# A change to a kernel

A Trainium2 kernel in raw Bass. Each change is traced through the code before it is run; then its result is given, and at the end why.

## The inputs

From the reference program:

~~~python
kernel_name = 'mk_prb_d1_jaxref_r4_1d2902'
_drawn_inputs = setup_inputs
def setup_inputs(seed: int=0):
    np.random.seed(seed)
    _w = jnp.asarray
    def _L0_attn_setup():
        import jax, jax.numpy as jnp
        import numpy as np
        import math
        H = 512
        NH = 16
        HD = H // NH
        THETA = 10000.0
        def rotate_half(x):
            x1, x2 = (x[..., :HD // 2], x[..., HD // 2:])
            return jnp.concatenate((-x2, x1), axis=-1)
        def rope_tables(seq_len, dtype):
            inv_freq = 1.0 / THETA ** (np.arange(0, HD, 2, dtype=np.float32) / HD)
            t = np.arange(seq_len, dtype=np.float32)
            freqs = np.einsum('i,j->ij', t, inv_freq)
            emb = np.concatenate((freqs, freqs), axis=-1)
            return (jnp.asarray(np.cos(emb), dtype), jnp.asarray(np.sin(emb), dtype))
        key = jax.random.key(seed)
        ks = jax.random.split(key, 5)
        B, S = (2, 512)
        scale = 1.0 / math.sqrt(H)
        return {'hidden_states': jax.random.normal(ks[0], (B, S, H), jnp.float32), 'Wq': jax.random.normal(ks[1], (H, H), jnp.float32) * scale, 'Wk': jax.random.normal(ks[2], (H, H), jnp.float32) * scale, 'Wv': jax.random.normal(ks[3], (H, H), jnp.float32) * scale, 'Wo': jax.random.normal(ks[4], (H, H), jnp.float32) * scale}
    _L0_attn_in = _L0_attn_setup()
    def _L0_ffn_setup():
        import jax, jax.numpy as jnp
        import numpy as np
        E = 64
        K = 4
        H = 512
        I = 384
        C = 64
        B, S = (1, 512)
        key = jax.random.key(seed)
        ks = jax.random.split(key, 8)
        sh = 1.0 / np.sqrt(H).astype(np.float32)
        si = 1.0 / np.sqrt(I).astype(np.float32)
        return {'x': jax.random.normal(ks[0], (B, S, H), jnp.float32), 'w_router': jax.random.normal(ks[1], (E, H), jnp.float32) * sh, 'w_gate': jax.random.normal(ks[2], (E, H, I), jnp.float32) * sh, 'w_up': jax.random.normal(ks[3], (E, H, I), jnp.float32) * sh, 'w_down': jax.random.normal(ks[4], (E, I, H), jnp.float32) * si, 'w_sh_gate': jax.random.normal(ks[5], (H, I), jnp.float32) * sh, 'w_sh_up': jax.random.normal(ks[6], (H, I), jnp.float32) * sh, 'w_sh_down': jax.random.normal(ks[7], (I, H), jnp.float32) * si}
    _L0_ffn_in = _L0_ffn_setup()
    _d = {'L0_attn_hidden_states': _L0_attn_in['hidden_states'], 'L0_attn_Wq': _L0_attn_in['Wq'], 'L0_attn_Wk': _L0_attn_in['Wk'], 'L0_attn_Wv': _L0_attn_in['Wv'], 'L0_attn_Wo': _L0_attn_in['Wo'], 'L0_ffn_w_router': _L0_ffn_in['w_router'], 'L0_ffn_w_gate': _L0_ffn_in['w_gate'], 'L0_ffn_w_up': _L0_ffn_in['w_up'], 'L0_ffn_w_down': _L0_ffn_in['w_down'], 'L0_ffn_w_sh_gate': _L0_ffn_in['w_sh_gate'], 'L0_ffn_w_sh_up': _L0_ffn_in['w_sh_up'], 'L0_ffn_w_sh_down': _L0_ffn_in['w_sh_down']}
    _x0 = _d['L0_attn_hidden_states']
    _d['L0_attn_hidden_states'] = jax.random.normal(jax.random.fold_in(jax.random.key(seed), 1), (8, 512, 512), dtype=_x0.dtype)
    del _x0
    return _d
def setup_inputs(seed=0):
    import zlib
    import numpy as np
    out = dict(_drawn_inputs(seed))
    spreads = {}
    factors = {}
    for name, (base, spread) in spreads.items():
        noise = np.random.default_rng([zlib.crc32(name.encode()), seed]).standard_normal(out[name].shape)
        drawn = base * np.exp(spread * noise) if base else spread * noise
        out[name] = jnp.asarray(drawn.astype(out[name].dtype))
    for name, factor in factors.items():
        out[name] = (out[name] * factor).astype(out[name].dtype)
    return out
~~~

## The kernel

This version passes the check below. Parts that the changes do not touch are left out, as marked.

~~~python
from contextlib import ExitStack
import numpy as np
import concourse.bass as bass
from concourse import mybir
ALU = mybir.AluOpType
ACT = mybir.ActivationFunctionType
AX_X = mybir.AxisListType.X
F32 = mybir.dt.float32
F32R = mybir.dt.float32r
BF16 = mybir.dt.bfloat16
U32 = mybir.dt.uint32
START = 1
FIRST = 16
P = 128
B, S, H = 8, 512, 512
NH, HD = 16, 32
E, TOPK, CAP, I = 64, 4, 64, 384
T = B * S
NT = S // P
KC = H // P
IC = I // P
NG = NH * HD // P
GH = NH // NG
PAIRS = E // 2 // B
assert PAIRS == NG
SCALE = HD ** -0.5
EPS = 1e-5
SPLIT = 3 * HD
SHIFT = SPLIT + 2
KOFF = (0, 512, 1024, 896)
PW = 1280
def split_weights(nc, act, dve, stage, parts, loaded, loads, hi_done, lo_done, n, who):
    src = stage[:, 0:parts[0].shape[1] * parts[0].shape[2]].rearrange("p (a b) -> p a b", b=parts[0].shape[2])
    if who == "act":
        act.wait_ge(loaded, loads)
        nc.scalar.activation(parts[0], src, ACT.Copy).then_inc(hi_done, 1)
    else:
        dve.wait_ge(loaded, loads)
        dve.wait_ge(hi_done, n + 1)
        nc.vector.tensor_tensor(parts[1], src, parts[0].bitcast(F32), ALU.subtract).then_inc(lo_done, 1)
def three_products(nc, out, left, right, chunks):
    last = None
    terms = [(c, a, b) for c in chunks for a, b in ((0, 0), (0, 1), (1, 0))]
    for m, (c, a, b) in enumerate(terms):
        last = nc.tensor.matmul(out, left(a, c), right(b, c), start=(m == 0), stop=(m == len(terms) - 1))
    return last
def build(nc, d):
    with ExitStack() as whole:
        def sbw(name, shape, dt=F32):
            return whole.enter_context(nc.sbuf_tensor(name, shape, dt))
        ident = sbw("ident", [P, P])
        w_parts = [sbw(f"w_{'hl'[a]}", [P, 4, KC, H], F32R) for a in range(2)]
        stage_one(nc, d, ident, w_parts)
        stage_two(nc, d, ident, w_parts)
def stage_one(nc, d, ident, w_parts):
    with ExitStack() as ctx:
        def sb(name, shape, dt=F32):
            return ctx.enter_context(nc.sbuf_tensor(name, shape, dt))
        def sem(name):
            return ctx.enter_context(nc.semaphore(name))
        counts = []
        def count(name):
            counts.append(sem(name))
            return counts[-1]
        def banks(name, n):
            return [ctx.enter_context(nc.psum_tensor(f"{name}{j}", [P, 512], F32)) for j in range(n)]
        tp, gt, up, yb = banks("tp", 2), banks("gt", 2), banks("up", 2), banks("yb", 2)
        stage = sb("stage", [P, KC * H])
        sg = [sb(f"sg_{a}", [P, KC, I], F32R) for a in "hl"]
        su = [sb(f"su_{a}", [P, KC, I], F32R) for a in "hl"]
        sd = [sb(f"sd_{a}", [P, IC, H], F32R) for a in "hl"]
        wr = [sb(f"wr_{a}", [P, KC, P], F32R) for a in "hl"]
        x_in = sb("x_in", [P, 2, NT, H])
        xn = sb("xn", [P, NT, H])
        xT = [sb(f"xT_{a}", [P, KC, S], F32R) for a in "hl"]
        h = sb("h", [P, 2, S])
        hT = [sb(f"hT_{a}", [P, IC, S], F32R) for a in "hl"]
        y_out = sb("y_out", [P, 2, H])
        stat = sb("stat", [P, NT, 6])
        mv = sb("mv", [P, NT, 2])
        veps = sb("veps", [P, NT])
        rstd = sb("rstd", [P, NT])
        neg_half = sb("neg_half", [P, NT])
        idle = sb("idle", [P, 1])
        pool_idle = sb("pool_idle", [P, 1])
        lgT = sb("lgT", [P, S])
        lg = sb("lg", [P, NT, E])
        top = sb("top", [P, NT, 8])
# ... lines 89 to 98 left out
        before = sb("before", [P, E])
# ... lines 100 to 102 left out
        ones_b = sb("ones_b", [P, P], BF16)
# ... lines 104 to 109 left out
        entry = sb("entry", [P, 2, NT * TOPK, 2])
        const_in = sem("const_in")
        init_done = sem("init_done")
        w_loaded = sem("w_loaded")
        w_hi, w_lo = sem("w_hi"), sem("w_lo")
        x_loaded = [count(f"x_loaded{u}") for u in range(2)]
        x_free = [count(f"x_free{u}") for u in range(2)]
        dv = count("dv")
        var_ready, rstd_ready, pool_const = count("var_ready"), count("rstd_ready"), sem("pool_const")
        xn_ready, xn_stored = count("xn_ready"), count("xn_stored")
        tp_full, logits_read, rank_read = count("tp_full"), count("logits_read"), count("rank_read")
        xT_hi, xT_lo = count("xT_hi"), count("xT_lo")
        lgT_ready, ex_in, ex_ready = count("lgT_ready"), count("ex_in"), count("ex_ready")
        gu_full = count("gu_full")
        tanh_ready, h_ready, hT_hi, hT_lo = count("tanh_ready"), count("h_ready"), count("hT_hi"), count("hT_lo")
        y_full = count("y_full")
        y_ready, y_stored = count("y_ready"), [count(f"y_stored{u}") for u in range(2)]
        chosen_ready = count("chosen_ready")
        entry_ready, entry_done = count("entry_ready"), [sem(f"entry_done{u}") for u in range(2)]
        xv = d["x"].rearrange("(n t p) c -> n p t c", t=NT, p=P)
        xnv = d["xn_rows"][0:T, :].rearrange("(n t p) c -> n p t c", t=NT, p=P)
        ov = d["out"][0:T, :].rearrange("(n t p) c -> n t p c", t=NT, p=P)
        weights = [(d["sh_gate"].rearrange("(k p) i -> p k i", p=P), sg, I),
                   (d["sh_up"].rearrange("(k p) i -> p k i", p=P), su, I),
                   (d["sh_down"].rearrange("(k p) i -> p k i", p=P), sd, H),
                   (d["wrT2"].rearrange("(k p) i -> p k i", p=P), wr, P)]
        weights += [(d["wT"][j].rearrange("(k p) o -> p k o", p=P), [w[:, j] for w in w_parts], H)
                    for j in range(4)]
        NW = len(weights)
        CONSTS = [(ident, "ident"), (iota_e, "iota_e"), (lower, "lower"), (tok, "tok0"), (spill, "spill0")]
        TP_LOGITS_T, TP_LOGITS, TP_RANK, TP_N = KC, KC + 1, KC + 2, KC + 3
        def tp_use(i, u, k):
            m = TP_N * u + k
            return m % 2, START + 2 * TP_N * i + m + 1
        def tp_released(n, k):
            read, value = [(logits_read, n), (rank_read, n), (xT_lo, KC * n + 1), (xT_lo, KC * n + 2),
                           (xT_lo, KC * n + 3), (xT_lo, KC * n + 4), (lgT_ready, n + 1)][k]
            return read, START + value
        def both(body, eng):
            with eng.Fori(0, B // 2) as i:
                for u in range(2):
                    body(i, u)
        block = ctx.enter_context(nc.Block())
        @block.sync
        def _(sp):
            for s in counts:
                sp.sem_inc(s, START)
            for t, name in CONSTS:
                sp.dma_start(t[:], d[name]).then_inc(const_in, 16)
            sp.dma_start(d["out"][T:T + CAP, :], d["zeros"]).then_inc(init_done, 16)
            for n, (src, parts, width) in enumerate(weights):
                if n:
                    sp.wait_ge(w_hi, n)
                    sp.wait_ge(w_lo, n)
                chunks = src.shape[1]
                sp.dma_start(stage[:, 0:chunks * width].rearrange("p (k n) -> p k n", k=chunks), src)\
                    .then_inc(w_loaded, 16)
            def sequence(i, u):
                n = 2 * i + u
                sp.wait_ge(x_free[u], START + i)
                sp.dma_start(x_in[:, u], xv[bass.ds(n, 1)].rearrange("o p t c -> p (o t) c"))\
                    .then_inc(x_loaded[u], 16)
                sp.wait_ge(xn_ready, START + n + 1)
                sp.dma_start(xnv[bass.ds(n, 1)].rearrange("o p t c -> p (o t) c"), xn[:]).then_inc(xn_stored, 16)
                for t in range(NT):
                    sp.wait_ge(y_ready, START + NT * n + t + 1)
                    sp.dma_start(ov[bass.ds(n, 1), t].rearrange("o p c -> p (o c)"), y_out[:, t % 2])\
                        .then_inc(y_stored[t % 2], 16)
            both(sequence, sp)
            sp.wait_ge(init_done, 16)
            sp.wait_ge(xn_stored, START + 16 * B)
            for u in range(2):
                sp.wait_ge(y_stored[u], START + 16 * B * NT // 2)
        @block.gpsimd
        def _(pool):
            nc.gpsimd.memset(neg_half[:], -0.5).then_inc(pool_const, 1)
            nc.gpsimd.dma_start(d["slots"][0:E * CAP, :], d["slots0"]).then_inc(entry_done[0], FIRST)
            nc.gpsimd.dma_start(d["xn_rows"][T:T + CAP, :], d["zeros"]).then_inc(entry_done[1], FIRST)
            pool.wait_ge(pool_const, 1)
            for u in range(2):
                pool.wait_ge(entry_done[u], FIRST)
            def sequence(i, u):
                n = 2 * i + u
                pool.wait_ge(var_ready, START + n + 1)
                nc.gpsimd.tensor_tensor(rstd[:], veps[:], neg_half[:], ALU.pow).then_inc(rstd_ready, 1)
                pool.wait_ge(entry_ready, START + n + 1)
                nc.gpsimd.tensor_tensor(pool_idle[:], neg_half[:, 0:1], neg_half[:, 1:2], ALU.add)
                for k in range(NT * TOPK):
                    nc.gpsimd.indirect_dma_start(
                        out=d["slots"], out_offset=bass.IndirectOffsetOnAxis(ap=row_u[:, u, k:k + 1], axis=0),
                        in_=entry[:, u, k, :], in_offset=None).then_inc(entry_done[u], 16)
            both(sequence, pool)
            for u in range(2):
                pool.wait_ge(entry_done[u], FIRST + 16 * NT * TOPK * B // 2)
        @block.scalar
        def _(act):
            for n, (src, parts, width) in enumerate(weights):
                split_weights(nc, act, None, stage, [parts[0][:], parts[1][:]], w_loaded, 16 * (n + 1),
                              w_hi, w_lo, n, "act")
            def sequence(i, u):
                n = 2 * i + u
                act.wait_ge(gu_full, START + IC * n)
                for k in range(KC):
                    b, full = tp_use(i, u, k)
                    act.wait_ge(tp_full, full)
                    nc.scalar.activation(xT[0][:, k], tp[b][:], ACT.Copy).then_inc(xT_hi, 1)
                b, full = tp_use(i, u, TP_LOGITS_T)
                act.wait_ge(tp_full, full)
                nc.scalar.activation(lgT[:], tp[b][:], ACT.Copy).then_inc(lgT_ready, 1)
                for c in range(IC):
                    m = IC * u + c
                    act.wait_ge(gu_full, START + 2 * IC * i + m + 1)
                    act.wait_ge(hT_lo, START + 2 * IC * i + max(m - 1, 0))
                    nc.scalar.activation(h[:, m % 2], gt[m % 2][:], ACT.Tanh, scale=0.5).then_inc(tanh_ready, 1)
                    act.wait_ge(h_ready, START + 2 * IC * i + m + 1)
                    if c == 0:
                        act.wait_ge(y_full, START + NT * n)
                    nc.scalar.activation(hT[0][:, c], h[:, m % 2], ACT.Copy).then_inc(hT_hi, 1)
                    if c == 1:
                        act.wait_ge(ex_in, START + n + 1)
                        nc.scalar.activation(ex[:], ex[:], ACT.Exp).then_inc(ex_ready, 1)
            both(sequence, act)
        @block.vector
        def _(dve):
            dve.wait_ge(const_in, 16 * len(CONSTS))
            nc.vector.memset(before[:], 0.0)
            nc.vector.memset(before_b[:], 0.0)
            nc.vector.memset(ones_b[:], 1.0)
            nc.vector.tensor_copy(lower_b[:], lower[:]).then_inc(chosen_ready, 1)
            for n, (src, parts, width) in enumerate(weights):
                split_weights(nc, None, dve, stage, [parts[0][:], parts[1][:]], w_loaded, 16 * (n + 1),
                              w_hi, w_lo, n, "dve")
            CHAIN = 22
            def sequence(i, u):
                n = 2 * i + u
                links = [0]
                def link(ins):
                    links[0] += 1
                    ins.then_inc(dv, 1)
                    dve.wait_ge(dv, START + CHAIN * n + links[0])
                def apart():
                    nc.vector.memset(idle[:], 0.0)
                dve.wait_ge(x_loaded[u], START + 16 * (i + 1))
                for t in range(NT):
                    last = nc.vector.bn_stats(stat[:, t], x_in[:, u, t])
                link(last)
                apart()
                for t in range(NT):
                    last = nc.vector.bn_aggr(mv[:, t], stat[:, t])
                link(last)
                nc.vector.tensor_scalar(veps[:], mv[:, :, 1], EPS, None, ALU.add).then_inc(var_ready, 1)
                dve.wait_ge(rstd_ready, START + n + 1)
                dve.wait_ge(xn_stored, START + 16 * n)
                dve.wait_ge(xT_lo, START + KC * n)
                for t in range(NT):
                    last = nc.vector.tensor_scalar(xn[:, t], x_in[:, u, t], mv[:, t, 0:1], rstd[:, t:t + 1],
                                                   ALU.subtract, ALU.mult)
                last.then_inc(xn_ready, 1)
                for k in range(KC):
                    b, full = tp_use(i, u, k)
                    dve.wait_ge(xT_hi, START + KC * n + k + 1)
                    nc.vector.tensor_tensor(xT[1][:, k], tp[b][:], xT[0][:, k].bitcast(F32), ALU.subtract)\
                        .then_inc(xT_lo, 1)
                def gate(c):
                    m = IC * u + c
                    dve.wait_ge(tanh_ready, START + 2 * IC * i + m + 1)
                    hb = h[:, m % 2]
                    link(nc.vector.scalar_tensor_tensor(out=hb, in0=hb, scalar=1.0, in1=gt[m % 2][:],
                                                        op0=ALU.add, op1=ALU.mult))
                    nc.vector.scalar_tensor_tensor(out=hb, in0=hb, scalar=0.5, in1=up[m % 2][:],
                                                   op0=ALU.mult, op1=ALU.mult)\
                        .then_inc(h_ready, 1)
                    dve.wait_ge(hT_hi, START + 2 * IC * i + m + 1)
                    nc.vector.tensor_tensor(hT[1][:, c], hb, hT[0][:, c].bitcast(F32), ALU.subtract)\
                        .then_inc(hT_lo, 1)
                b, full = tp_use(i, u, TP_LOGITS)
                gate(0)
                dve.wait_ge(tp_full, full)
                link(nc.vector.tensor_copy(lg[:], tp[b][:].rearrange("p (t e) -> p t e", t=NT)[:, :, 0:E]))
                apart()
                for t in range(NT):
                    last = nc.vector.max(top[:, t], lg[:, t])
                link(last)
                apart()
                for t in range(NT):
                    last = nc.vector.max_index(top_i[:, t], top[:, t], lg[:, t])
                last.then_inc(logits_read, 1)
                link(nc.vector.tensor_tensor(ex[:], top[:, :, 0:TOPK], top[:, :, 0:1].to_broadcast([P, NT, TOPK]),
                                             ALU.subtract))
# ... lines 299 to 305 left out
                link(nc.vector.tensor_tensor(pr[:, :, 0:2], oh[:, :, 0:2], oh[:, :, 2:4], ALU.add))
                nc.vector.tensor_tensor(chosen[:], pr[:, :, 0], pr[:, :, 1], ALU.add).then_inc(chosen_ready, 1)
                gate(1)
                dve.wait_ge(ex_ready, START + n + 1)
# ... lines 310 to 313 left out
                                        esum[:].unsqueeze(2).to_broadcast([P, NT, TOPK]), ALU.mult)
                link(nc.vector.tensor_copy(entry[:, u, :, 0].rearrange("p (t j) -> p t j", j=TOPK),
                                           tok[:].unsqueeze(2).to_broadcast([P, NT, TOPK])))
                gate(2)
                for t in range(NT):
                    yu = t % 2
                    dve.wait_ge(y_full, START + NT * n + t + 1)
                    dve.wait_ge(y_stored[yu], START + 16 * (2 * n + t // 2))
                    last = nc.vector.tensor_tensor(y_out[:, yu], yb[yu][:], x_in[:, u, t], ALU.add)\
                        .then_inc(y_ready, 1)
                b, full = tp_use(i, u, TP_RANK)
                dve.wait_ge(tp_full, full)
                rank = tp[b][:, 0:NT * E].rearrange("p (t e) -> p t e", e=E)
                nc.vector.tensor_tensor(pr, oh, rank.unsqueeze(2).to_broadcast([P, NT, TOPK, E]), ALU.mult)\
                    .then_inc(rank_read, 1)
                dve.wait_ge(rank_read, START + n + 1)
                link(nc.vector.reduce_sum(place[:], prod[:], AX_X))
                nc.vector.tensor_scalar(fits[:], place[:], float(CAP), None, ALU.is_lt)
# ... lines 332 to 336 left out
                nc.vector.tensor_copy(row_u[:, u], row[:]).then_inc(entry_ready, 1)
                nc.vector.tensor_scalar(tok[:], tok[:], float(S), None, ALU.add).then_inc(x_free[u], 1)
                nc.vector.tensor_scalar(spill[:], spill[:], float(S * TOPK), None, ALU.add)
                link(nc.vector.tensor_tensor(pr[:, 0:2, 0], chosen[:, 0:2], chosen[:, 2:4], ALU.add))
                link(nc.vector.tensor_tensor(chosen_sum[:], pr[:, 0, 0], pr[:, 1, 0], ALU.add))
                link(nc.vector.tensor_tensor(before[:], before[:], chosen_sum[:], ALU.add))
                link(nc.vector.tensor_copy(before_b[:], before[:]))
                assert links[0] == CHAIN, links[0]
            both(sequence, dve)
        @block.tensor
        def _(pe):
            pe.wait_ge(const_in, 16 * len(CONSTS))
            pe.wait_ge(w_lo, NW)
            pe.wait_ge(chosen_ready, START + 1)
            def sequence(i, u):
                n = 2 * i + u
                pe.wait_ge(xn_ready, START + n + 1)
                for k in range(KC):
                    b, _ = tp_use(i, u, k)
                    pe.wait_ge(*tp_released(n, k))
                    for t in range(NT):
                        last = nc.tensor.transpose(tp[b][:, t * P:(t + 1) * P], xn[:, t, k * P:(k + 1) * P], ident[:])
                    last.then_inc(tp_full, 1)
                pe.wait_ge(xT_lo, START + KC * (n + 1))
                b, _ = tp_use(i, u, TP_LOGITS_T)
                pe.wait_ge(*tp_released(n, TP_LOGITS_T))
                three_products(nc, tp[b][:], lambda a, k: wr[a][:, k], lambda a, k: xT[a][:, k], range(KC))\
                    .then_inc(tp_full, 1)
                for c in range(IC):
                    m = IC * u + c
                    pe.wait_ge(h_ready, START + 2 * IC * i + max(m - 1, 0))
                    for w, bank in ((sg, gt), (su, up)):
                        last = three_products(nc, bank[m % 2][:], lambda a, k: w[a][:, k, c * P:(c + 1) * P],
                                              lambda a, k: xT[a][:, k], range(KC))
                    last.then_inc(gu_full, 1)
                    if c == 0:
                        b, _ = tp_use(i, u, TP_LOGITS)
                        pe.wait_ge(lgT_ready, START + n + 1)
                        pe.wait_ge(*tp_released(n, TP_LOGITS))
                        for t in range(NT):
                            last = nc.tensor.transpose(tp[b][:, t * P:(t + 1) * P], lgT[:, t * P:(t + 1) * P], ident[:])
                        last.then_inc(tp_full, 1)
                last = None
                b, _ = tp_use(i, u, TP_RANK)
                pe.wait_ge(*tp_released(n, TP_RANK))
                pe.wait_ge(chosen_ready, START + n + 2)
                pe.wait_ge(gu_full, START + 2 * IC * i + IC * (u + 1))
                rank = tp[b][:, 0:NT * E]
                nc.tensor.matmul(rank, lower_b[:], chosen[:].rearrange("p t e -> p (t e)"), start=True, stop=False)
                for t in range(NT - 1):
                    later = NT - 1 - t
                    nc.tensor.matmul(tp[b][:, (t + 1) * E:NT * E], ones_b[:],
                                     chosen[:, t:t + 1].to_broadcast([P, later, E]), start=False, stop=False)
                nc.tensor.matmul(rank, ones_b[:], before_b[:].unsqueeze(1).to_broadcast([P, NT, E]),
                                 start=False, stop=True).then_inc(tp_full, 1)
                for t in range(NT):
                    yu = t % 2
                    if t == 0:
                        pe.wait_ge(hT_lo, START + IC * (n + 1))
                    pe.wait_ge(y_ready, START + NT * n + max(t - 1, 0))
                    last = three_products(nc, yb[yu][:], lambda a, c: hT[a][:, c, t * P:(t + 1) * P],
                                          lambda a, c: sd[a][:, c], range(IC))
                    last.then_inc(y_full, 1)
            both(sequence, pe)
def stage_two(nc, d, ident, w_parts):
    with ExitStack() as ctx:
        def sb(name, shape, dt=F32):
            return ctx.enter_context(nc.sbuf_tensor(name, shape, dt))
        def sem(name):
            return ctx.enter_context(nc.semaphore(name))
        counts = []
        def count(name):
            counts.append(sem(name))
            return counts[-1]
        def bank(name):
            return ctx.enter_context(nc.psum_tensor(name, [P, 512], F32))
# ... lines 413 to 421 left out
        parts = sb("parts", [P, 2, NT, GH, SPLIT], F32R)
# ... lines 423 to 444 left out
        pool_idle = sb("pool_idle2", [P, 48])
        idle = sb("idle2", [P, 10 * NG])
# ... lines 447 to 460 left out
        gu_full, tanh_ready, gated, he_ready = count("gu_full2"), count("tanh_ready2"), count("gated"), count("he_ready")
# ... lines 462 to 471 left out
        S_PIECES = s_pieces([P * (t + 1) for t in range(NT)])
        T_PIECES = s_pieces([P * (NT - t) for t in range(NT)])
        EXPS = sum(len(x) for x in T_PIECES)
# ... lines 475 to 477 left out
        def stack_uses(g):
            return [(("stack", g, h, j), (q_ready, k_ready)[j], GH * g + h + 1) for h in range(GH) for j in range(2)]
# ... lines 480 to 492 left out
        RING_N = len(uses)
# ... lines 494 to 497 left out
        def bank_of(*name):
            return ring[number[name] % 4]
        def full(i, *name):
            return ring_full, START + RING_N * i + number[name] + 1
# ... lines 502 to 513 left out
        def _(sp):
            for s in counts:
                sp.sem_inc(s, START)
            sp.dma_start(cos[:], d["cos"]).then_inc(const_in, 16)
            sp.dma_start(sin[:], d["sin"]).then_inc(const_in, 16)
            lists = d["slots"][0:E * CAP, :]
            sp.dma_start(table[:], lists.rearrange("(q p) c -> p q c", p=P)).then_inc(table_in, 16)
            sp.dma_start(table_s[:], lists.rearrange("(e p) c -> p e c", p=CAP)).then_inc(table_in, 16)
            with sp.Fori(0, B) as i:
                def rows(t):
                    if t < 2:
                        sp.wait_ge(ring_full, START + RING_N * i)
                    else:
                        sp.wait_ge(xt_used, START + 3 * i + t - 1)
                    sp.dma_start(xt[t % 2][:], xnv[bass.ds(i, 1), t].rearrange("o p c -> p (o c)"))\
                        .then_inc(xt_in[t % 2], 16)
                def gate_up(g):
                    sp.wait_ge(gu_full, START + PAIRS * i + g)
                    for ab in range(2):
                        for w in range(2):
                            sp.dma_start(wgu[:, w, ab], gv[w][bass.ds(i * 2 * PAIRS + (2 * g + ab), 1)]
                                         .rearrange("e p k i -> p (e k) i")).then_inc(gu_in, 16)
                def down(g):
                    sp.wait_ge(ye_full, START + PAIRS * i + g)
                    for ab in range(2):
                        sp.dma_start(wdn[:, ab], dv_[bass.ds(i * 2 * PAIRS + (2 * g + ab), 1)]
                                     .rearrange("e p k i -> p (e k) i")).then_inc(dn_in, 16)
                rows(0)
                rows(1)
                rows(2)
                rows(3)
                for g in range(NG):
                    gate_up(g)
                    down(g)
        @block.gpsimd
        def _(pool):
# ... lines 550 to 553 left out
            def take_wait():
                n = next(pool_cells)
                nc.gpsimd.tensor_tensor(pool_idle[:, n:n + 1], pool_zero[:, 0:1], pool_zero[:, 1:2], ALU.add)
            pool_cells = iter(range(pool_idle.shape[1]))
            with pool.Fori(0, B) as i:
                NOW = 2 * PAIRS
# ... lines 560 to 631 left out
                def stack(g):
                    for h in range(GH):
                        act.wait_ge(*full(i, "stack", g, h, 0))
                        nc.scalar.activation(stacks[0][0:SPLIT, h], bank_of("stack", g, h, 0)[0:SPLIT, :],
                                             ACT.Copy).then_inc(q_ready, 1)
# ... lines 637 to 645 left out
                def heads_out(g):
                    act.wait_ge(o_ready, START + NG * i + g + 1)
                    nc.scalar.activation(xo[0][:, g], t2[:], ACT.Copy).then_inc(o_hi, 1)
# ... lines 649 to 705 left out
                def stack(g):
                    for h in range(GH):
                        dve.wait_ge(*full(i, "stack", g, h, 1))
                        nc.vector.tensor_copy(stacks[1][0:SPLIT, h], bank_of("stack", g, h, 1)[0:SPLIT, :])\
                            .then_inc(k_ready, 1)
# ... lines 711 to 728 left out
                def expert_out(g):
                    dve.wait_ge(ye_full, START + PAIRS * i + g + 1)
                    dve.wait_ge(added, FIRST + 16 * (12 * i + 2 * g))
                    nc.vector.tensor_scalar(ye[:], eb[:], table[:, bass.ds(i * PAIRS + g, 1), 1], None, ALU.mult)\
                        .then_inc(ye_ready, 1)
# ... lines 734 to 784 left out
                def acquire(*name):
                    pe.wait_ge(*released(i, *name))
                    return bank_of(*name)
# ... lines 788 to 906 left out
_OUT_ROWS = T + CAP
def _constants():
# ... lines 909 to 911 left out
    c["iota_e"] = np.tile(np.arange(E, dtype=np.float32), (P, 1))
# ... lines 913 to 929 left out
def kernel(**inputs):
# ... lines 931 to 944 left out
    d = {k: nc.dram_tensor(f"in_{k}", v.shape, mybir.dt.from_np(v.dtype), kind="ExternalInput").ap()
         for k, v in arrays.items()}
    d["out"] = nc.dram_tensor("out_rows", [_OUT_ROWS, H], F32, kind="ExternalOutput").ap()
    d["xn_rows"] = nc.dram_tensor("xn_rows", [T + CAP, H], F32).ap()
    d["slots"] = nc.dram_tensor("slots", [E * CAP + T * TOPK, 2], F32).ap()
# ... lines 950 to 953 left out
~~~

## The check

Each version is built for the chip and then run in the instruction-level simulator with its race detector on. The run must end, and the outputs must be finite and agree with the reference within bounds. A version can fail by a data race, a semaphore race, a deadlock, NaN or inf, wrong values, a read of memory that it has not written, or a refusal by the build. The simulator fills memory that was never written with NaN and refuses most reads of bytes that still belong to an earlier tile.

## Change 1, to the kernel above

~~~diff
--- before.py
+++ after.py
@@ -29,15 +29,6 @@
 SHIFT = SPLIT + 2
 KOFF = (0, 512, 1024, 896)
 PW = 1280
-def split_weights(nc, act, dve, stage, parts, loaded, loads, hi_done, lo_done, n, who):
-    src = stage[:, 0:parts[0].shape[1] * parts[0].shape[2]].rearrange("p (a b) -> p a b", b=parts[0].shape[2])
-    if who == "act":
-        act.wait_ge(loaded, loads)
-        nc.scalar.activation(parts[0], src, ACT.Copy).then_inc(hi_done, 1)
-    else:
-        dve.wait_ge(loaded, loads)
-        dve.wait_ge(hi_done, n + 1)
-        nc.vector.tensor_tensor(parts[1], src, parts[0].bitcast(F32), ALU.subtract).then_inc(lo_done, 1)
 def three_products(nc, out, left, right, chunks):
     last = None
     terms = [(c, a, b) for c in chunks for a, b in ((0, 0), (0, 1), (1, 0))]
@@ -65,7 +56,7 @@
         def banks(name, n):
             return [ctx.enter_context(nc.psum_tensor(f"{name}{j}", [P, 512], F32)) for j in range(n)]
         tp, gt, up, yb = banks("tp", 2), banks("gt", 2), banks("up", 2), banks("yb", 2)
-        stage = sb("stage", [P, KC * H])
+        stage = sb("stage", [P, 2, KC * H])
         sg = [sb(f"sg_{a}", [P, KC, I], F32R) for a in "hl"]
         su = [sb(f"su_{a}", [P, KC, I], F32R) for a in "hl"]
         sd = [sb(f"sd_{a}", [P, IC, H], F32R) for a in "hl"]
@@ -112,6 +103,8 @@
         init_done = sem("init_done")
         w_loaded = sem("w_loaded")
         w_hi, w_lo = sem("w_hi"), sem("w_lo")
+        wa_loaded, wa_hi, wa_lo = count("wa_loaded"), count("wa_hi"), count("wa_lo")
+        stats = count("stats")
         x_loaded = [count(f"x_loaded{u}") for u in range(2)]
         x_free = [count(f"x_free{u}") for u in range(2)]
         dv = count("dv")
@@ -129,26 +122,41 @@
         xv = d["x"].rearrange("(n t p) c -> n p t c", t=NT, p=P)
         xnv = d["xn_rows"][0:T, :].rearrange("(n t p) c -> n p t c", t=NT, p=P)
         ov = d["out"][0:T, :].rearrange("(n t p) c -> n t p c", t=NT, p=P)
-        weights = [(d["sh_gate"].rearrange("(k p) i -> p k i", p=P), sg, I),
+        weights = [(d["wrT2"].rearrange("(k p) i -> p k i", p=P), wr, P),
+                   (d["sh_gate"].rearrange("(k p) i -> p k i", p=P), sg, I),
                    (d["sh_up"].rearrange("(k p) i -> p k i", p=P), su, I),
-                   (d["sh_down"].rearrange("(k p) i -> p k i", p=P), sd, H),
-                   (d["wrT2"].rearrange("(k p) i -> p k i", p=P), wr, P)]
-        weights += [(d["wT"][j].rearrange("(k p) o -> p k o", p=P), [w[:, j] for w in w_parts], H)
-                    for j in range(4)]
+                   (d["sh_down"].rearrange("(k p) i -> p k i", p=P), sd, H)]
         NW = len(weights)
+        wTv = d["wT"].rearrange("j (k p) o -> j p k o", p=P)
+        def staged(n):
+            src, _, width = weights[n]
+            k = src.shape[1]
+            return stage[:, n % 2, 0:k * width].rearrange("p (k n) -> p k n", k=k)
         CONSTS = [(ident, "ident"), (iota_e, "iota_e"), (lower, "lower"), (tok, "tok0"), (spill, "spill0")]
         TP_LOGITS_T, TP_LOGITS, TP_RANK, TP_N = KC, KC + 1, KC + 2, KC + 3
         def tp_use(i, u, k):
-            m = TP_N * u + k
-            return m % 2, START + 2 * TP_N * i + m + 1
-        def tp_released(n, k):
-            read, value = [(logits_read, n), (rank_read, n), (xT_lo, KC * n + 1), (xT_lo, KC * n + 2),
-                           (xT_lo, KC * n + 3), (xT_lo, KC * n + 4), (lgT_ready, n + 1)][k]
+            if k < KC:
+                m = k if type(i) is int and i + u == 0 else TP_N * u + k - 1
+            elif k == TP_RANK:
+                m = TP_N * u + TP_N + KC - 1
+            else:
+                m = TP_N * u + k
+            bank = m % 2
+            if k == TP_RANK and type(i) is int and 2 * i + u == B - 1:
+                m -= KC
+            return tp[bank], START + 2 * TP_N * i + m + 1
+        def tp_released(n, k, after=1):
+            if k == TP_RANK and not after:
+                return lgT_ready, START + n + 1
+            read, value = [(lgT_ready, n), (logits_read, n), (xT_lo, KC * n + 1), (xT_lo, KC * n + 2),
+                           (xT_lo, KC * n + KC), (rank_read, n), (xT_lo, KC * (n + 1) + 3)][k]
             return read, START + value
         def both(body, eng):
-            with eng.Fori(0, B // 2) as i:
+            with eng.Fori(0, B // 2 - 1) as i:
                 for u in range(2):
-                    body(i, u)
+                    body(i, u, 2)
+            for u in range(2):
+                body(B // 2 - 1, u, 1 - u)
         block = ctx.enter_context(nc.Block())
         @block.sync
         def _(sp):
@@ -157,24 +165,36 @@
             for t, name in CONSTS:
                 sp.dma_start(t[:], d[name]).then_inc(const_in, 16)
             sp.dma_start(d["out"][T:T + CAP, :], d["zeros"]).then_inc(init_done, 16)
-            for n, (src, parts, width) in enumerate(weights):
-                if n:
-                    sp.wait_ge(w_hi, n)
-                    sp.wait_ge(w_lo, n)
-                chunks = src.shape[1]
-                sp.dma_start(stage[:, 0:chunks * width].rearrange("p (k n) -> p k n", k=chunks), src)\
-                    .then_inc(w_loaded, 16)
-            def sequence(i, u):
-                n = 2 * i + u
+            def load_x(i, u):
                 sp.wait_ge(x_free[u], START + i)
-                sp.dma_start(x_in[:, u], xv[bass.ds(n, 1)].rearrange("o p t c -> p (o t) c"))\
+                sp.dma_start(x_in[:, u], xv[bass.ds(2 * i + u, 1)].rearrange("o p t c -> p (o t) c"))\
                     .then_inc(x_loaded[u], 16)
+            def store_xn(n):
                 sp.wait_ge(xn_ready, START + n + 1)
                 sp.dma_start(xnv[bass.ds(n, 1)].rearrange("o p t c -> p (o t) c"), xn[:]).then_inc(xn_stored, 16)
+            load_x(0, 0)
+            for n, (src, parts, width) in enumerate(weights):
+                if n >= 2:
+                    sp.wait_ge(w_hi, n - 1)
+                    sp.wait_ge(w_lo, n - 1)
+                sp.dma_start(staged(n), src).then_inc(w_loaded, 16)
+            load_x(0, 1)
+            store_xn(0)
+            sp.wait_ge(w_lo, NW)
+            def sequence(i, u, after):
+                n = 2 * i + u
+                if u == 0:
+                    sp.wait_ge(wa_lo, START + i)
+                    sp.dma_start(stage[:, 0].rearrange("p (k n) -> p k n", k=KC),
+                                 wTv[bass.ds(i, 1)].rearrange("o p k n -> p (o k) n")).then_inc(wa_loaded, 16)
+                if after:
+                    store_xn(n + 1)
                 for t in range(NT):
                     sp.wait_ge(y_ready, START + NT * n + t + 1)
                     sp.dma_start(ov[bass.ds(n, 1), t].rearrange("o p c -> p (o c)"), y_out[:, t % 2])\
                         .then_inc(y_stored[t % 2], 16)
+                if after == 2:
+                    load_x(i + 1, u)
             both(sequence, sp)
             sp.wait_ge(init_done, 16)
             sp.wait_ge(xn_stored, START + 16 * B)
@@ -188,10 +208,14 @@
             pool.wait_ge(pool_const, 1)
             for u in range(2):
                 pool.wait_ge(entry_done[u], FIRST)
-            def sequence(i, u):
-                n = 2 * i + u
+            def inverse_deviation(n):
                 pool.wait_ge(var_ready, START + n + 1)
                 nc.gpsimd.tensor_tensor(rstd[:], veps[:], neg_half[:], ALU.pow).then_inc(rstd_ready, 1)
+            inverse_deviation(0)
+            def sequence(i, u, after):
+                n = 2 * i + u
+                if after:
+                    inverse_deviation(n + 1)
                 pool.wait_ge(entry_ready, START + n + 1)
                 nc.gpsimd.tensor_tensor(pool_idle[:], neg_half[:, 0:1], neg_half[:, 1:2], ALU.add)
                 for k in range(NT * TOPK):
@@ -203,19 +227,23 @@
                 pool.wait_ge(entry_done[u], FIRST + 16 * NT * TOPK * B // 2)
         @block.scalar
         def _(act):
-            for n, (src, parts, width) in enumerate(weights):
-                split_weights(nc, act, None, stage, [parts[0][:], parts[1][:]], w_loaded, 16 * (n + 1),
-                              w_hi, w_lo, n, "act")
-            def sequence(i, u):
+            def x_high(i, u):
                 n = 2 * i + u
                 act.wait_ge(gu_full, START + IC * n)
                 for k in range(KC):
                     b, full = tp_use(i, u, k)
                     act.wait_ge(tp_full, full)
-                    nc.scalar.activation(xT[0][:, k], tp[b][:], ACT.Copy).then_inc(xT_hi, 1)
+                    nc.scalar.activation(xT[0][:, k], b[:], ACT.Copy).then_inc(xT_hi, 1)
+            for n, (src, parts, width) in enumerate(weights):
+                act.wait_ge(w_loaded, 16 * (n + 1))
+                nc.scalar.activation(parts[0][:], staged(n), ACT.Copy).then_inc(w_hi, 1)
+                if n == 1:
+                    x_high(0, 0)
+            def sequence(i, u, after):
+                n = 2 * i + u
                 b, full = tp_use(i, u, TP_LOGITS_T)
                 act.wait_ge(tp_full, full)
-                nc.scalar.activation(lgT[:], tp[b][:], ACT.Copy).then_inc(lgT_ready, 1)
+                nc.scalar.activation(lgT[:], b[:], ACT.Copy).then_inc(lgT_ready, 1)
                 for c in range(IC):
                     m = IC * u + c
                     act.wait_ge(gu_full, START + 2 * IC * i + m + 1)
@@ -228,6 +256,12 @@
                     if c == 1:
                         act.wait_ge(ex_in, START + n + 1)
                         nc.scalar.activation(ex[:], ex[:], ACT.Exp).then_inc(ex_ready, 1)
+                if after:
+                    x_high(i + u, 1 - u)
+                if u == 0:
+                    act.wait_ge(wa_loaded, START + 16 * (i + 1))
+                    nc.scalar.activation(w_parts[0][:, bass.ds(i, 1)].rearrange("p o k n -> p (o k n)"), stage[:, 0],
+                                         ACT.Copy).then_inc(wa_hi, 1)
             both(sequence, act)
         @block.vector
         def _(dve):
@@ -236,40 +270,52 @@
             nc.vector.memset(before_b[:], 0.0)
             nc.vector.memset(ones_b[:], 1.0)
             nc.vector.tensor_copy(lower_b[:], lower[:]).then_inc(chosen_ready, 1)
+            def link(ins, sem, value):
+                ins.then_inc(sem, 1)
+                dve.wait_ge(sem, START + value)
+            def apart():
+                nc.vector.memset(idle[:], 0.0)
+            def normalize(i, u):
+                n = 2 * i + u
+                dve.wait_ge(x_loaded[u], START + 16 * (i + 1))
+                apart()
+                for t in range(NT):
+                    last = nc.vector.bn_stats(stat[:, t], x_in[:, u, t])
+                link(last, stats, 2 * n + 1)
+                apart()
+                for t in range(NT):
+                    last = nc.vector.bn_aggr(mv[:, t], stat[:, t])
+                link(last, stats, 2 * n + 2)
+                nc.vector.tensor_scalar(veps[:], mv[:, :, 1], EPS, None, ALU.add).then_inc(var_ready, 1)
+                dve.wait_ge(xn_stored, START + 16 * n)
+                dve.wait_ge(xT_lo, START + KC * n)
+                dve.wait_ge(rstd_ready, START + n + 1)
+                for t in range(NT):
+                    last = nc.vector.tensor_scalar(xn[:, t], x_in[:, u, t], mv[:, t, 0:1], rstd[:, t:t + 1],
+                                                   ALU.subtract, ALU.mult)
+                last.then_inc(xn_ready, 1)
+            def x_low(i, u, chunks=range(KC)):
+                n = 2 * i + u
+                for k in chunks:
+                    b, full = tp_use(i, u, k)
+                    dve.wait_ge(xT_hi, START + KC * n + k + 1)
+                    nc.vector.tensor_tensor(xT[1][:, k], b[:], xT[0][:, k].bitcast(F32), ALU.subtract)\
+                        .then_inc(xT_lo, 1)
+            normalize(0, 0)
             for n, (src, parts, width) in enumerate(weights):
-                split_weights(nc, None, dve, stage, [parts[0][:], parts[1][:]], w_loaded, 16 * (n + 1),
-                              w_hi, w_lo, n, "dve")
-            CHAIN = 22
-            def sequence(i, u):
+                dve.wait_ge(w_hi, n + 1)
+                nc.vector.tensor_tensor(parts[1][:], staged(n), parts[0][:].bitcast(F32), ALU.subtract)\
+                    .then_inc(w_lo, 1)
+                if n == 1:
+                    x_low(0, 0)
+            CHAIN = 20
+            straight = link
+            def sequence(i, u, after):
                 n = 2 * i + u
                 links = [0]
                 def link(ins):
                     links[0] += 1
-                    ins.then_inc(dv, 1)
-                    dve.wait_ge(dv, START + CHAIN * n + links[0])
-                def apart():
-                    nc.vector.memset(idle[:], 0.0)
-                dve.wait_ge(x_loaded[u], START + 16 * (i + 1))
-                for t in range(NT):
-                    last = nc.vector.bn_stats(stat[:, t], x_in[:, u, t])
-                link(last)
-                apart()
-                for t in range(NT):
-                    last = nc.vector.bn_aggr(mv[:, t], stat[:, t])
-                link(last)
-                nc.vector.tensor_scalar(veps[:], mv[:, :, 1], EPS, None, ALU.add).then_inc(var_ready, 1)
-                dve.wait_ge(rstd_ready, START + n + 1)
-                dve.wait_ge(xn_stored, START + 16 * n)
-                dve.wait_ge(xT_lo, START + KC * n)
-                for t in range(NT):
-                    last = nc.vector.tensor_scalar(xn[:, t], x_in[:, u, t], mv[:, t, 0:1], rstd[:, t:t + 1],
-                                                   ALU.subtract, ALU.mult)
-                last.then_inc(xn_ready, 1)
-                for k in range(KC):
-                    b, full = tp_use(i, u, k)
-                    dve.wait_ge(xT_hi, START + KC * n + k + 1)
-                    nc.vector.tensor_tensor(xT[1][:, k], tp[b][:], xT[0][:, k].bitcast(F32), ALU.subtract)\
-                        .then_inc(xT_lo, 1)
+                    straight(ins, dv, CHAIN * n + links[0])
                 def gate(c):
                     m = IC * u + c
                     dve.wait_ge(tanh_ready, START + 2 * IC * i + m + 1)
@@ -285,7 +331,7 @@
                 b, full = tp_use(i, u, TP_LOGITS)
                 gate(0)
                 dve.wait_ge(tp_full, full)
-                link(nc.vector.tensor_copy(lg[:], tp[b][:].rearrange("p (t e) -> p t e", t=NT)[:, :, 0:E]))
+                link(nc.vector.tensor_copy(lg[:], b[:].rearrange("p (t e) -> p t e", t=NT)[:, :, 0:E]))
                 apart()
                 for t in range(NT):
                     last = nc.vector.max(top[:, t], lg[:, t])
@@ -314,16 +360,20 @@
                                         esum[:].unsqueeze(2).to_broadcast([P, NT, TOPK]), ALU.mult)
                 link(nc.vector.tensor_copy(entry[:, u, :, 0].rearrange("p (t j) -> p t j", j=TOPK),
                                            tok[:].unsqueeze(2).to_broadcast([P, NT, TOPK])))
+                if after:
+                    normalize(i + u, 1 - u)
                 gate(2)
                 for t in range(NT):
+                    if after and t % 2 == 0:
+                        x_low(i + u, 1 - u, (t, t + 1))
                     yu = t % 2
                     dve.wait_ge(y_full, START + NT * n + t + 1)
                     dve.wait_ge(y_stored[yu], START + 16 * (2 * n + t // 2))
-                    last = nc.vector.tensor_tensor(y_out[:, yu], yb[yu][:], x_in[:, u, t], ALU.add)\
+                    nc.vector.tensor_tensor(y_out[:, yu], yb[yu][:], x_in[:, u, t], ALU.add)\
                         .then_inc(y_ready, 1)
                 b, full = tp_use(i, u, TP_RANK)
                 dve.wait_ge(tp_full, full)
-                rank = tp[b][:, 0:NT * E].rearrange("p (t e) -> p t e", e=E)
+                rank = b[:, 0:NT * E].rearrange("p (t e) -> p t e", e=E)
                 nc.vector.tensor_tensor(pr, oh, rank.unsqueeze(2).to_broadcast([P, NT, TOPK, E]), ALU.mult)\
                     .then_inc(rank_read, 1)
                 dve.wait_ge(rank_read, START + n + 1)
@@ -341,29 +391,37 @@
                 link(nc.vector.tensor_tensor(chosen_sum[:], pr[:, 0, 0], pr[:, 1, 0], ALU.add))
                 link(nc.vector.tensor_tensor(before[:], before[:], chosen_sum[:], ALU.add))
                 link(nc.vector.tensor_copy(before_b[:], before[:]))
+                if u == 0:
+                    dve.wait_ge(wa_hi, START + i + 1)
+                    wa = [w[:, bass.ds(i, 1)].rearrange("p o k n -> p (o k n)") for w in w_parts]
+                    nc.vector.tensor_tensor(wa[1], stage[:, 0], wa[0].bitcast(F32), ALU.subtract).then_inc(wa_lo, 1)
                 assert links[0] == CHAIN, links[0]
             both(sequence, dve)
         @block.tensor
         def _(pe):
             pe.wait_ge(const_in, 16 * len(CONSTS))
-            pe.wait_ge(w_lo, NW)
             pe.wait_ge(chosen_ready, START + 1)
-            def sequence(i, u):
+            def turn_x(i, u, chunks=range(KC)):
                 n = 2 * i + u
                 pe.wait_ge(xn_ready, START + n + 1)
-                for k in range(KC):
+                for k in chunks:
                     b, _ = tp_use(i, u, k)
                     pe.wait_ge(*tp_released(n, k))
                     for t in range(NT):
-                        last = nc.tensor.transpose(tp[b][:, t * P:(t + 1) * P], xn[:, t, k * P:(k + 1) * P], ident[:])
+                        last = nc.tensor.transpose(b[:, t * P:(t + 1) * P], xn[:, t, k * P:(k + 1) * P], ident[:])
                     last.then_inc(tp_full, 1)
+            turn_x(0, 0)
+            def sequence(i, u, after):
+                n = 2 * i + u
                 pe.wait_ge(xT_lo, START + KC * (n + 1))
                 b, _ = tp_use(i, u, TP_LOGITS_T)
+                pe.wait_ge(w_lo, 1)
                 pe.wait_ge(*tp_released(n, TP_LOGITS_T))
-                three_products(nc, tp[b][:], lambda a, k: wr[a][:, k], lambda a, k: xT[a][:, k], range(KC))\
+                three_products(nc, b[:], lambda a, k: wr[a][:, k], lambda a, k: xT[a][:, k], range(KC))\
                     .then_inc(tp_full, 1)
                 for c in range(IC):
                     m = IC * u + c
+                    pe.wait_ge(w_lo, 3)
                     pe.wait_ge(h_ready, START + 2 * IC * i + max(m - 1, 0))
                     for w, bank in ((sg, gt), (su, up)):
                         last = three_products(nc, bank[m % 2][:], lambda a, k: w[a][:, k, c * P:(c + 1) * P],
@@ -374,29 +432,42 @@
                         pe.wait_ge(lgT_ready, START + n + 1)
                         pe.wait_ge(*tp_released(n, TP_LOGITS))
                         for t in range(NT):
-                            last = nc.tensor.transpose(tp[b][:, t * P:(t + 1) * P], lgT[:, t * P:(t + 1) * P], ident[:])
+                            last = nc.tensor.transpose(b[:, t * P:(t + 1) * P], lgT[:, t * P:(t + 1) * P], ident[:])
                         last.then_inc(tp_full, 1)
-                last = None
+                if after:
+                    turn_x(i + u, 1 - u, (0, 1))
+                def down(t, chunks):
+                    yu = t % 2
+                    for m, (c, p, q) in enumerate((c, p, q) for c in chunks for p, q in ((0, 0), (0, 1), (1, 0))):
+                        last = nc.tensor.matmul(yb[yu][:], hT[p][:, c, t * P:(t + 1) * P], sd[q][:, c],
+                                                start=(c == 0 and m == 0), stop=(c == IC - 1 and m % 3 == 2))
+                    if chunks[-1] == IC - 1:
+                        last.then_inc(y_full, 1)
+                pe.wait_ge(w_lo, NW)
+                pe.wait_ge(y_ready, START + NT * n)
+                pe.wait_ge(hT_lo, START + IC * (n + 1) - 1)
+                down(0, range(IC - 1))
+                down(1, range(IC - 1))
+                pe.wait_ge(hT_lo, START + IC * (n + 1))
+                down(0, [IC - 1])
+                down(1, [IC - 1])
+                pe.wait_ge(y_ready, START + NT * n + 1)
+                down(2, range(IC))
+                if after:
+                    turn_x(i + u, 1 - u, (2, 3))
+                pe.wait_ge(y_ready, START + NT * n + 2)
+                down(3, range(IC))
                 b, _ = tp_use(i, u, TP_RANK)
-                pe.wait_ge(*tp_released(n, TP_RANK))
+                pe.wait_ge(*tp_released(n, TP_RANK, after))
                 pe.wait_ge(chosen_ready, START + n + 2)
-                pe.wait_ge(gu_full, START + 2 * IC * i + IC * (u + 1))
-                rank = tp[b][:, 0:NT * E]
+                rank = b[:, 0:NT * E]
                 nc.tensor.matmul(rank, lower_b[:], chosen[:].rearrange("p t e -> p (t e)"), start=True, stop=False)
                 for t in range(NT - 1):
                     later = NT - 1 - t
-                    nc.tensor.matmul(tp[b][:, (t + 1) * E:NT * E], ones_b[:],
+                    nc.tensor.matmul(b[:, (t + 1) * E:NT * E], ones_b[:],
                                      chosen[:, t:t + 1].to_broadcast([P, later, E]), start=False, stop=False)
                 nc.tensor.matmul(rank, ones_b[:], before_b[:].unsqueeze(1).to_broadcast([P, NT, E]),
                                  start=False, stop=True).then_inc(tp_full, 1)
-                for t in range(NT):
-                    yu = t % 2
-                    if t == 0:
-                        pe.wait_ge(hT_lo, START + IC * (n + 1))
-                    pe.wait_ge(y_ready, START + NT * n + max(t - 1, 0))
-                    last = three_products(nc, yb[yu][:], lambda a, c: hT[a][:, c, t * P:(t + 1) * P],
-                                          lambda a, c: sd[a][:, c], range(IC))
-                    last.then_inc(y_full, 1)
             both(sequence, pe)
 def stage_two(nc, d, ident, w_parts):
     with ExitStack() as ctx:
~~~

### Trace

1. Hunks in order.
 - `split_weights` is removed. `stage` becomes `[P, 2, KC*H]`, 8 KiB per partition more.
 - Counters `wa_loaded, wa_hi, wa_lo, stats` are added, all in `counts`.
 - `weights` shrinks to four entries, `wrT2` first. `wT` moves to a pass of four trips through `stage[:, 0]`.
 - `tp_use` now returns a bank tensor, and the numbering of `tp` uses changes. `tp_released` is rewritten. `both` runs three loop trips and then a peeled pair.
 - SP, Pool, ACT, DVE and PE get prologues for block 0, and the work of block n+1 moves into block n.
 - PE moves the rank matmuls behind the down products, which are split by chunk.

2. Order of `tp` uses on PE. Prologue: x0..x3 of block 0. Block 0 then does LT, L, x0', x1' of the next block, x2', x3', R. That is 7 uses per block after 4 in the prologue.
 - Global indices: prologue 0..3; block n has LT 7n+4, L 7n+5, x0' 7n+6, x1' 7n+7, x2' 7n+8, x3' 7n+9, R 7n+10. The last block has LT 53, L 54, R 55.
 - `tp_use`: LT has k=4, m=7u+4; L has m=7u+5; R has m=7u+7+4-1=7u+10. These agree.
 - x of block n with k<4, general: m=7u+k-1, total 7n+k-1. For block 1 x0 this gives 6, which is 7*0+6. It agrees. In the prologue i is the int 0, so m=k.
 - For u=1, `x_high(i + u, 1 - u)` calls with i+1, u=0: value 14(i+1)+k-1 = 14i+13+k, and 7(2i+1)+6+k = 14i+13+k. It agrees.
 - Last R: n=7, m=7+10-4=13, total 42+13=55. It agrees.

3. Is `type(i) is int` right in every call? In the peeled pair i is 3, so i+u is 3 or 4, not 0. `x_high(3, 1)` for block 7: m=7+k-1, total 42+6+k = 48+k, and block 6 x0' is 7*6+6=48. It agrees. Inside the loop i is a symbol, and `i + u` with u=0 could be returned as the symbol or an expression, not as int 0. For `2 * i + u == B - 1` the term `type(i) is int` guards. This closes.

4. Banks are index parity. Total per two blocks is 14, even, so m%2 is the parity of the whole index. The last R has m=13, bank 1; index 55 is odd. It agrees.

5. `tp_released`: each use must wait for the reader of the use two before it.
 - LT(n), 7n+4: previous in the bank is 7n+2, which is x3 of block n for n≥1 (x0=7n-1, x1=7n, x2=7n+1, x3=7n+2). Entry k=4 waits for xT_lo 4n+4, so x3 is read. For n=0 index 2 is x2, and 4 covers it.
 - L(n), 7n+5: previous is 7n+3 = R(n-1), waits `rank_read` n. For n=0 index 3 is x3 of block 0; `rank_read` 0 is trivial, yet PE waited `xT_lo` ≥ START+4 before LT. It closes.
 - x0 of block n, index 7n-1 = 7(n-1)+6: previous is LT(n-1), waits `lgT_ready` n. It agrees; in the prologue n=0 is trivial.
 - x1: previous is L(n-1), `logits_read` n. `logits_read` fires after `max_index`, which follows the copy from the bank with its link. Good.
 - x2: previous x0, xT_lo 4n+1. x3: previous x1, xT_lo 4n+2. In the prologue the same.
 - R(n), 7n+10: previous is x2' of block n+1, xT_lo 4(n+1)+3. Good. For the last block R=55, previous is 53=LT, waits `lgT_ready` n+1. Good.
 - List positions: k=0 lgT, 1 logits, 2 and 3 xT_lo, 4 xT_lo KC*n+KC, 5 rank_read, 6 xT_lo. LT=4, L=5, R=6. They match.
 - `xT_lo` implies ACT has read as well, since DVE waits for `xT_hi` k+1.

6. Does `xT` get overwritten while PE reads it? ACT `x_high` of n+1 waits `gu_full` START+3(n+1), so all gate/up and LT products of block n are done. `x_high(i+u, 1-u)` has n'=n+1, IC*n'. DVE writes xT[1] after `xT_hi` of that chunk. Good.

7. `normalize` for n+1 writes `xn`: waits `xn_stored` 16(n+1), and `xT_lo` KC*(n+1), meaning block n's transposes were read. It runs during block n after `x_low` of block n. SP stores: `store_xn(n+1)` in block n; `store_xn(0)` in the prologue. `stat`, `mv`, `veps`, `rstd`: `veps` of n+1 is written after DVE used `rstd` n, which follows Pool's read of `veps`. Pool writes `rstd` n+1 after `var_ready` n+2. DVE's reads of `rstd` n precede `var_ready` in one queue; does the increment certify their completion? `xn_ready` n+1 precedes the `xn_stored` wait by a full round trip, and intermediate links follow. Before `normalize(n+1)`, DVE passes many links and `x_low`, whose chain through PE needs `xn_ready`. It closes.
 In `normalize` `mv` is written by `bn_aggr`, then linked. `stats` values 2n+1, 2n+2 increase in order n=0..7. Good.

8. Is `x_in[:, 1-u]` safe? `load_x(i+1, u)` waits `x_free[u]` START+i+1, one per block of that u. `x_free` is incremented by the `tok` update after `reduce_sum` links, by which point the y additions of that block have finished. `x_loaded[u]` START+16(i+1). Block 0 and 1 come from the prologue; block n loads n+2 when `after==2`, n=0..5. Eight loads. Good.
 SP in block n stores `xn` n+1 first, which needs `xn_ready` n+2, made by DVE before `gate(2)`; that does not need y. Block 1's x is loaded in the prologue. Good.

9. Deadlock walk, block 0. SP prologue: `load_x(0,0)`, weights 0,1, then weight 2 needs `w_hi` 1, `w_lo` 1. DVE runs `normalize(0,0)` first: needs x, and Pool `inverse_deviation(0)`, which waits only for Pool's own DMAs. Then w 0, 1, then `x_low(0,0)`, needing ACT `x_high`, needing PE `turn_x`: bank 0 third use waits xT_lo 1, given by DVE. ACT k=2 waits `tp_full` 3. All proceed. Weights 2, 3 follow. `store_xn(0)` follows. SP waits `w_lo` 4.
 SP then loads wT 0 to stage[:,0], after `w_lo` NW, so ACT and DVE have read both halves. `w_lo` follows `w_hi`. Good.
 PE block 0: LT, gate/up c=0, L transposes after `lgT_ready`; c=1; c=2 needs `h_ready` 1. Then x0', x1' need `xn_ready` 2, which DVE makes after the softmax and before `gate(2)`.
 DVE softmax needs `ex_ready`, which ACT issues at c=1, after `hT_hi`. ACT at c=2 waits `gu_full` 3, `hT_lo` ≥ 1, and then `h_ready` from `gate(2)`. DVE `normalize(1)` waits `xn_stored` 16, `xT_lo` 4, Pool. Pool in block 0 does `inverse_deviation(1)` first. Good.

10. After `gate(2)`: DVE t=0 runs `x_low` chunks 0,1, needing ACT `x_high` k=0,1 after c=2, and PE x0', x1', issued before down. Good. Then DVE waits y_full 1. PE does down(0), down(1) with `hT_lo` up to 3n+3. DVE adds t=0, t=1. PE down(2) waits `y_ready` 1, then x2', x3' wait xT_lo 4(n+1)+1, +2: already met. DVE at t=2 runs `x_low` (2,3): ACT reads them. Meanwhile down(2) has gone before. Then y t=2, t=3; PE down(3) needs `y_ready` 2. R needs xT_lo +3. Good; no cycle.
 ACT k=2,3 wait `tp_full` for x2', which needs PE past down(2), which needs `y_ready` 1, from DVE t=0. Good. SP y stores follow after `store_xn`. Good.

11. Chosen and before. R(n) reads `chosen`, `before_b`, waits `chosen_ready` n+2. `chosen_ready` n+2 comes in block n, after the previous block's `before_b` link. DVE rewrites `chosen` in block n+1 after `rank` of n. Good. `dv` chain: the removed two links make CHAIN 20, and the `idle` memset stays harmless.

12. `yb` accumulation: `down(t, range(2))` begins start at c=0,m=0; the later call with chunks [2] has c=2, so no start, and stop at c=2. Between, banks alternate yb0 and yb1, different banks. m%3==2 marks the last of three terms. `last` is local to `down`, assigned in its loop. `range(IC-1)[-1]` is 1, not 2, so no increment. y_full order: t=0, then 1, 2, 3. Good. Does down(1) overwrite unread yb1? `y_ready` START+4n covers the previous block, and down(2) waits 4n+1, down(3) 4n+2. The first trip chunks with `hT_lo` 3n+2 cover c 0,1.
 ACT's overwrite of `hT` at c=0 waits `y_full` 4n. DVE's write of `hT[1]` follows `hT_hi`. Good.

13. Removed wait: `gu_full` before the rank matmuls; it only guarded PE's own order. `gt`/`up` reuse: PE block n+1 c=0 waits `h_ready` 6i+m-1, as before; `h_ready` m-1 shows gate m-2 has read. For u=0 of trip i, m=0 waits 6i, all earlier. Good. ACT's `h` write waits `hT_lo` 6i+m-1. Unchanged.

14. wT. `wa_loaded` 16(i+1), ACT writes `w_parts[0][:, ds(i,1)]` in u=0 blocks, four trips i=0..3, the peeled one with i=3 as an int; `bass.ds(3, 1)` is static. DVE waits `wa_hi` i+1 and writes part 1, `wa_lo`. SP waits `wa_lo` START+i. The order (o k n) flattening is [P, 2048]; stage[:,0] is [P, 2048]. `wTv[ds]` rearranged `"o p k n -> p (o k) n"` is [P,4,512]. `"p o k n -> p (o k n)"` merges contiguous dims. ACT reaches this after `x_high`; DVE after all its block links. `w_parts` F32R output, as before.
 DVE reads wa[0] only after `wa_hi`. The end: does anything make stage two wait for `wa_lo` 4? It is the same DVE queue, and the Block's end joins the engines. `stage` is also read by ACT only before `wa_hi`.

15. Semaphore starts. SP raises `counts` by START=1 first, and every wait on `wa_*`, `stats` uses START. Could an engine's increment arrive before SP's START? `stats` is incremented by DVE after `x_loaded`, waited START+16, which SP's own DMA follows; that DMA is issued after all `sem_inc`. Yet `chosen_ready` is raised after `const_in`, equally after. SP waits `x_free` START, its own. PE's `turn_x` waits `xn_ready` START+1. Closed.
 `x_free[1]` START+0 in `load_x(0,1)` is likewise met.

16. Two in-flight loads now share `w_loaded`: weights 0 and 1 are both issued without a wait between, so ACT's `w_loaded ≥ 16` could be met by parts of both. SP issues
 `sp.dma_start(staged(n), src).then_inc(w_loaded, 16)`
 for n=0 and n=1 back to back; only `if n >= 2` waits. The Trainium skill's DMA page states that when two DMAs in flight share one semaphore, the wait for the first can pass before it has landed, because completions of the second fill the count. So `act.wait_ge(w_loaded, 16)` for n=0 can be met by different increments. Before the change, load n waited for `w_hi` n, so only one was in flight.
 Same-ring descriptors do not remove this, as engines finish independently. For n=2: it waits `w_hi` 1, `w_lo` 1, while load 1 may still be in flight, so the wait for 32 has the same flaw.

17. Does another counter mix so? `const_in` and `entry_done` wait for the total only. `xn_stored`: store n+1 needs `xn_ready`, which follows `xn_stored` of n. `y_stored` per parity: t=2 store needs `y_ready` after `y_stored` of t=0. `x_loaded[u]`: one in flight. `wa_loaded`: one in flight. Only `w_loaded` is mixed.

18. Space: growth is 8 KiB plus nothing else large; the left-out tiles prevent a full sum. Printed stage-one tiles: w_parts 64 KiB, stage 16, sg and su 24, sd 12, wr 4, x_in 16, xn 8, xT 16, h 4, hT 12, y_out 4, lgT 2, lg 1: about 183 KiB, with the left-out `pr`/`oh` tiles near 16 elements by 64 each (4 KiB each). A refusal is possible but not shown.

19. Ranking: the `w_loaded` sharing is present in the program on every schedule, at the first wait of ACT, and the check's detector looks for a wait that different increments can meet. The bank numbering, deadlock walk and accumulation closed. The forecast is a semaphore race on `w_loaded`, with an overfull SBUF the remaining alternative.

Verdict before the run: it fails with a semaphore race (chance of passing: 10 in 100).

### Result

The version failed with a semaphore race.

~~~text
SemaphoreRace: Activation (I-484) waits for semaphore $102 w_loaded >= 16, which can be met by SP (I-92) (incremented it to 16) and also by SP (I-93) (incremented it to 32): on hardware the wait may pass after either.
~~~

## Trying a fix

Step 16 found it. I-92 and I-93 are the loads of weights 0 and 1, whose increments (16, then 32) share w_loaded, and I-484 is the ACT wait for 16. Each half of `stage` needs its own semaphore, because at most one load per half is in flight.

~~~diff
--- before.py
+++ after.py
@@ -102,5 +102,5 @@
         const_in = sem("const_in")
         init_done = sem("init_done")
-        w_loaded = sem("w_loaded")
+        w_loaded = [sem(f"w_loaded{u}") for u in range(2)]
         w_hi, w_lo = sem("w_hi"), sem("w_lo")
         wa_loaded, wa_hi, wa_lo = count("wa_loaded"), count("wa_hi"), count("wa_lo")
@@ -178,5 +178,5 @@
                     sp.wait_ge(w_hi, n - 1)
                     sp.wait_ge(w_lo, n - 1)
-                sp.dma_start(staged(n), src).then_inc(w_loaded, 16)
+                sp.dma_start(staged(n), src).then_inc(w_loaded[n % 2], 16)
             load_x(0, 1)
             store_xn(0)
@@ -236,5 +236,5 @@
                     nc.scalar.activation(xT[0][:, k], b[:], ACT.Copy).then_inc(xT_hi, 1)
             for n, (src, parts, width) in enumerate(weights):
-                act.wait_ge(w_loaded, 16 * (n + 1))
+                act.wait_ge(w_loaded[n % 2], 16 * (n // 2 + 1))
                 nc.scalar.activation(parts[0][:], staged(n), ACT.Copy).then_inc(w_hi, 1)
                 if n == 1:
~~~

Load 2 waits for `w_hi` 1, raised after ACT passed its wait for load 0; load 3 does the same after load 1. The waits become 16, 16, 32, 32, each with one load that can meet it. DVE reads `stage` after `w_hi`, so it needs no new wait. The cost is one semaphore. The main risk is a second fault in the moved work or in left-out lines, although the recounted `tp` uses and other counters close. Chance of passing: 77 in 100.

The patched version failed with a data race.

~~~text
RaceCondition: Single-core race (core 0)
WRITE(pool_idle) without proper synchronization with prior op WRITE(pool_idle) which is Pool instruction #119, but this WRITE is only synchronized with Pool instructions through #118.
Prior Instruction I-380 :  PL TensorTensor wait:S[entry_ready]>=8 out=[dt.float32@pool_idle_set:[[1, 128], [1, 1]]] in=[dt.float32@neg_half_set:[[4, 128], [1, 1]], dt.float32@neg_half_set+1:[[4, 128], [1, 1]]] op=AluOpType.add 
Current Instruction I-430 :  PL TensorTensor wait:S[entry_ready]>=9 out=[dt.float32@pool_idle_set:[[1, 128], [1, 1]]] in=[dt.float32@neg_half_set:[[4, 128], [1, 1]], dt.float32@neg_half_set+1:[[4, 128], [1, 1]]] op=AluOpType.add 
~~~

### A second try, on top of the first

The `w_loaded` fault is gone; a fault that it hid now shows. The `pool_idle` writes I-380 and I-430 wait for `entry_ready` 8 and 9, START + n + 1 for blocks 6 and 7. Block 7's entry is ordered after Pool's work only through a `rstd_ready` wait. The change issues block 7's `pow` in block 6, ahead of I-380, likely #118, and block 7 has `after` 0, so no `pow` lies between #119 and I-430. Earlier blocks are safe: `pow` of n+2 follows the idle write of n, and DVE waits for it before entry n+2. The two writes therefore need separate bytes or a wait of their own. One column per `u` suffices, since the writes of n and n+2 are always ordered by that `pow`.

~~~diff
--- before.py
+++ after.py
@@ -74,5 +74,5 @@
         neg_half = sb("neg_half", [P, NT])
         idle = sb("idle", [P, 1])
-        pool_idle = sb("pool_idle", [P, 1])
+        pool_idle = sb("pool_idle", [P, 2])
         lgT = sb("lgT", [P, S])
         lg = sb("lg", [P, NT, E])
@@ -218,5 +218,5 @@
                     inverse_deviation(n + 1)
                 pool.wait_ge(entry_ready, START + n + 1)
-                nc.gpsimd.tensor_tensor(pool_idle[:], neg_half[:, 0:1], neg_half[:, 1:2], ALU.add)
+                nc.gpsimd.tensor_tensor(pool_idle[:, u:u + 1], neg_half[:, 0:1], neg_half[:, 1:2], ALU.add)
                 for k in range(NT * TOPK):
                     nc.gpsimd.indirect_dma_start(
~~~

Block 6 writes column 0 and block 7 column 1. Column 1 was last written in block 5, before the `pow` of block 7, whose `rstd_ready` DVE waits for before `entry_ready` 9. The tile grows by 4 bytes per partition. The DVE `idle` memsets keep a `link` wait between them. The run reached the last block, so what remains is its tail, the left-out lines and stage two, which the change barely touches. Chance of passing: 85 in 100.

The patched version passed the check.

The passing run bears out both patches together. Two semaphores cure the weight-load fault and keep both loads in flight; separate columns remove the overlapping writes and add no wait, and no overlap is given up. The second try's "only through a `rstd_ready` wait" rests on left-out lines, where DVE may wait for `entry_done`; "likely #118" stays a guess. Its reason for "Earlier blocks are safe" orders only the writes of n and n+2. The adjacent writes of n and n+1 are ordered because DVE calls `normalize` for block n+2, which waits for that block's `pow`, inside block n+1 and before it raises that block's `entry_ready`. The patched version was not run on a chip.

## Why change 1 failed

The deciding rule is on the Trainium skill's DMA page: a semaphore shared by two DMAs in flight can fill with the later one's completions before the earlier one has landed. In the starting kernel `sp.wait_ge(w_hi, n)` and `sp.wait_ge(w_lo, n)` kept one load in flight.

The second fault has its own rule: the check wants a later Pool write of the same bytes ordered after the earlier one by a wait or an explicit drain, and Pool's program order is not enough for it. In the starting kernel each block issued its `pow` after the previous block's `pool_idle` write, and DVE waited for that `pow` before it raised `entry_ready`. Nothing printed reads `pool_idle`, and both writes store the same sum, so this fault could not change an output. The second patch changes no output either: it gives the check the separate bytes that it asks for.

A chip can be harmed by the first fault: the page reports stale reads when two DMAs in flight share a semaphore. ACT could then copy a partly landed `wrT2`. No chip run of this kernel is shown (not run).

The trace in hindsight. Step 16 decided the first failure, with the same wait and the same two loads as the message. No step followed the `pool_idle` writes after `inverse_deviation` moved ahead of them, so the second fault went unseen until the first was mended.

Step 9 is false where it says Pool "waits only for Pool's own DMAs": `inverse_deviation` waits for `var_ready`, raised by DVE in `normalize` before its `rstd_ready` wait, so no cycle follows. It also miscounts in "bank 0 third use": the use that waits for `xT_lo` 1 is x2, the third use of `tp` but the second of bank 0.

Step 8 is inexact in "stores `xn` n+1 first": for u == 0 the `wa_lo` wait and the wT load come before it. That wait is met at once for i = 0 and otherwise by DVE's work in the previous trip, so the conclusion stands.

Step 17 is false in "wait for the total only": Pool also waits for `entry_done[u]` at `FIRST`, 16, with one DMA on each. Whether other `entry_done` waits exist rests on left-out lines.

Step 14's engine join at the Block's end is unprinted. The patched version keeps the two-slot `stage` and passed, which settles step 18's space doubt.

To carry over. When a staging buffer is doubled and the wait between its loads is relaxed, check that no wait for only some of the loads now in flight together counts on a semaphore that they share; one semaphore for several loads is sound where the wait is for all of them, as with `const_in`. When work is moved a block ahead, check the peeled last block for writes that the moved work used to order.
